# A change to a kernel

A Trainium2 kernel in Tile for eight cores. Each change is traced through the code before it is run; then its result is given, and at the end why.

## The inputs

From the reference program:

~~~python
kernel_name = 'mk_adaln_d1_jaxref_r8_0d29f3'
_drawn_inputs = setup_float32
def setup_float32(seed: int=0):
    np.random.seed(seed)
    _w = jnp.asarray
    def _L0_attn_setup():
        import jax, jax.numpy as jnp
        import numpy as np
        EPS = 1.1920929e-07
        def _rms(x):
            return x * jax.lax.rsqrt(jnp.mean(x * x, axis=-1, keepdims=True) + EPS)
        key = jax.random.key(0)
        k0, k1, k2, k3 = jax.random.split(key, 4)
        B, S, D, DFF = (4, 256, 256, 1024)
        x = jax.random.normal(k0, (B, S, D), dtype=jnp.float32)
        w_qkv = jax.random.normal(k1, (3 * D, D), dtype=jnp.float32) * 0.02
        w_swiglu = jax.random.normal(k2, (2 * DFF, D), dtype=jnp.float32) * 0.02
        w_out = jax.random.normal(k3, (D, DFF), dtype=jnp.float32) * 0.02
        return {'x': x, 'w_qkv': w_qkv, 'w_swiglu': w_swiglu, 'w_out': w_out}
    _L0_attn_in = _L0_attn_setup()
    def _L0_ffn_setup():
        import jax, jax.numpy as jnp
        import numpy as np
        DIM_IN = 256
        DIM_HIDDEN = 1024
        key = jax.random.key(0)
        k_x, k_g, k_u, k_d = jax.random.split(key, 4)
        s_in = 1.0 / np.sqrt(DIM_IN)
        s_hid = 1.0 / np.sqrt(DIM_HIDDEN)
        x = jax.random.normal(k_x, (4, 256, DIM_IN), dtype=jnp.float32)
        w_gate = jax.random.uniform(k_g, (DIM_HIDDEN, DIM_IN), jnp.float32, -s_in, s_in)
        w_up = jax.random.uniform(k_u, (DIM_HIDDEN, DIM_IN), jnp.float32, -s_in, s_in)
        w_down = jax.random.uniform(k_d, (DIM_IN, DIM_HIDDEN), jnp.float32, -s_hid, s_hid)
        return {'x': x, 'w_gate': w_gate, 'w_up': w_up, 'w_down': w_down}
    _L0_ffn_in = _L0_ffn_setup()
    _L0_c = _w((lambda *s: np.random.randn(*s).astype(np.float32) * 0.05)(1, 256))
    _L0_wmod = _w((lambda *s: np.random.randn(*s).astype(np.float32) * 0.05)(256, 6 * 256) * 256 ** (-0.5))
    _d = {'L0_attn_x': _L0_attn_in['x'], 'L0_attn_w_qkv': _L0_attn_in['w_qkv'], 'L0_attn_w_swiglu': _L0_attn_in['w_swiglu'], 'L0_attn_w_out': _L0_attn_in['w_out'], 'L0_ffn_w_gate': _L0_ffn_in['w_gate'], 'L0_ffn_w_up': _L0_ffn_in['w_up'], 'L0_ffn_w_down': _L0_ffn_in['w_down'], 'L0_c': _L0_c, 'L0_wmod': _L0_wmod}
    _x0 = _d['L0_attn_x']
    _d['L0_attn_x'] = jax.random.normal(jax.random.fold_in(jax.random.key(0), 1), (1, 2048, 256), dtype=_x0.dtype)
    del _x0
    return _d
def setup_float32(seed=0):
    import zlib
    import numpy as np
    out = dict(_drawn_inputs(seed))
    spreads = {}
    factors = {'L0_attn_w_qkv': 8.0,
     'L0_attn_w_swiglu': 8.0,
     'L0_attn_w_out': 8.0,
     'L0_ffn_w_gate': 8.0,
     'L0_ffn_w_up': 8.0,
     'L0_ffn_w_down': 8.0}
    for name, (base, spread) in spreads.items():
        noise = np.random.default_rng([zlib.crc32(name.encode()), seed]).standard_normal(out[name].shape)
        drawn = base * np.exp(spread * noise) if base else spread * noise
        out[name] = jnp.asarray(drawn.astype(out[name].dtype))
    for name, factor in factors.items():
        out[name] = (out[name] * factor).astype(out[name].dtype)
    return out
def setup_inputs():
    return {k: jnp.asarray(v).astype(jnp.bfloat16) for k, v in setup_float32(0).items()}
~~~

## The kernel

This version passes the check below.

~~~python
import concourse.bass as bass
from concourse import mybir
from concourse.libnrt import PhysicalAddress, logical_to_physical_core_id
from concourse.kernels.custom_comms.operand import get_peer_info
F32 = mybir.dt.float32
BF = mybir.dt.bfloat16
ALU = mybir.AluOpType
AF = mybir.ActivationFunctionType
ET = mybir.EngineType
CORES = 8
P = 128
D = 256
H = 1024
RMS_EPS = 1.1920929e-07
LN_EPS = 1e-05
GROUP = [list(range(CORES))]
ALL = ("core_a", "core_b", "hbm")
PIECES = ((0, 0, 128), (1, 0, 64), (1, 64, 128))
def input_shard_spec():
    return {
        "L0_attn_x": (None, ALL, None),
        "L0_attn_w_swiglu": (ALL, None),
        "L0_attn_w_out": (None, ALL),
        "L0_ffn_w_gate": (ALL, None),
        "L0_ffn_w_up": (ALL, None),
        "L0_ffn_w_down": (None, ALL),
    }
def _to_rank0(arm):
    base = arm.logical - arm.logical % CORES
    at = lambda r: PhysicalAddress.from_phys(
        logical_to_physical_core_id(base + r, arm.node_id_4) % 128, node_id=arm.node_id_4
    )
    return arm.logical % CORES, at
def kernel(tc, ins, outs):
    nc = tc.nc
    pe, act, dve, pool, sp = nc.tensor, nc.scalar, nc.vector, nc.gpsimd, nc.sync
    x_d = ins["L0_attn_x"]
    out = outs[0]
    with (
        tc.sbuf_pool(name="sb", bufs=1) as sb,
        tc.psum_pool(name="ps", bufs=1) as ps,
        tc.manual_schedule(engines={ET.PE, ET.Activation, ET.DVE}),
    ):
        def S(name, shape, dt=F32):
            return sb.tile(shape, dt, name=name)
        def B(i, name, shape, dt=F32):
            return ps.tile(list(shape), dt, name=name, tag=f"b{i}", bufs=1)
        x = S("x", [P, 2, D], BF)
        c_sb = S("c_sb", [P, 2], BF)
        wqkv = S("wqkv", [P, 6, D], BF)
        wqkv_v = ins["L0_attn_w_qkv"].rearrange("(c p) d -> p c d", p=P)
        wmod_v = ins["L0_wmod"].rearrange("(p k) (s c) -> p k s c", k=2, s=6)
        wmod_a = S("wmod_a", [P, 2, 2, D], BF)
        wmod_g = S("wmod_g", [P, 2, 2, D], BF)
        wmod_b = S("wmod_b", [P, 2, 2, D], BF)
        wsw = S("wsw", [P, 2, D], BF)
        wsh = S("wsh", [P, 4, D], BF)
        sp.dma_start(out=x[:], in_=x_d[0].rearrange("(t p) d -> p t d", p=P))
        sp.dma_start(out=wqkv[:, 2:6], in_=wqkv_v[:, 2:6])
        act.dma_start(out=c_sb[:], in_=ins["L0_c"][0].rearrange("(p k) -> p k", k=2))
        act.dma_start(out=wmod_a[:], in_=wmod_v[:, :, 0:2])
        act.preload_act_table_set("natural_log_exp_and_others")
        sp.dma_start(out=wsw[:], in_=ins["L0_attn_w_swiglu"].rearrange("(i p) d -> p i d", p=P))
        sp.dma_start(out=wqkv[:, 0:2], in_=wqkv_v[:, 0:2])
        sp.dma_start(out=wmod_g[:], in_=wmod_v[:, :, 2:6:3])
        for i, w in ((0, "attn_w_out"), (3, "ffn_w_down")):
            sp.dma_start(
                out=wsh[:, i, :].rearrange("p (k f) -> p k f", k=2),
                in_=ins[f"L0_{w}"].rearrange("(k p) f -> p k f", k=2),
            )
        sp.dma_start(out=wsh[:, 1, :], in_=ins["L0_ffn_w_gate"][:, :])
        sp.dma_start(out=wsh[:, 2, :], in_=ins["L0_ffn_w_up"][:, :])
        sp.dma_start(out=wmod_b[:], in_=wmod_v[:, :, 3:5])
        ones = S("ones", [P, P], BF)
        dve.memset(ones[:], 1.0)
        warm_rhs = S("warm_rhs", [P, 512], BF)
        dve.memset(warm_rhs[:], 0.0)
        ident = S("ident", [P, P], BF)
        pool.affine_select(
            out=ident[:], in_=ones[:], pattern=[[-1, P]], compare_op=ALU.is_equal, fill=0.0, base=0, channel_multiplier=1
        )
        eps_ln = S("eps_ln", [P, 1])
        pool.memset(eps_ln[:], LN_EPS)
        neg_half = S("neg_half", [P, 2])
        pool.memset(neg_half[:], -0.5)
        tri = S("tri", [P, 2 * P], BF)
        pool.affine_select(
            out=tri[:, 0:P], in_=ones[:], pattern=[[1, P]], compare_op=ALU.is_ge, fill=0.0, base=0, channel_multiplier=-1
        )
        pool.memset(tri[:, P : 2 * P], 1.0)
        plus_a = S("plus_a", [P, 4])
        pool.memset(plus_a[:, 0:2], 0.0)
        pool.memset(plus_a[:, 2:4], 1.0)
        allt = S("allt", [P, CORES + 1, 4])
        pool.memset(allt[:, CORES, 0:2], 0.0)
        pool.memset(allt[:, CORES, 2:4], 1e-06)
        below = S("below", [P, CORES, CORES + 1])
        pool.memset(below[:], 1.0)
        pool.affine_select(
            out=below[:, :, 0:CORES],
            in_=below[:, :, 0:CORES],
            pattern=[[1, CORES], [-1, CORES]],
            compare_op=ALU.is_gt,
            fill=0.0,
            base=0,
            channel_multiplier=0,
        )
        pid = pool.partition_id()
        before = S("before", [P, 1, CORES + 1])
        pool.tensor_copy(before[:], below[:, bass.ds(pid, 1), :])
        warm_ps = B(6, "warm_ps", [P, 512])
        def warm(n, cols=512, dst=None):
            for _ in range(n):
                pe.matmul(
                    (warm_ps if dst is None else dst)[:, 0:cols],
                    lhsT=ones[:],
                    rhs=warm_rhs[:, 0:cols],
                    start=True,
                    stop=True,
                )
        def copy(eng, o, i):
            if eng is dve:
                dve.tensor_copy(o, i)
            else:
                act.activation(o, i, AF.Copy)
        def mod_cols(m, w, sc):
            for i in range(4):
                for k in range(2):
                    pe.matmul(
                        m[:, i : i + 1],
                        lhsT=w[:, k, i // 2, (i % 2) * P : (i % 2 + 1) * P],
                        rhs=sc[:, k : k + 1],
                        start=k == 0,
                        stop=k == 1,
                    )
        warm(6)
        st = S("st", [P, 2, 6])
        mv = S("mv", [P, 2, 2])
        lnv = S("lnv", [P, 2])
        rstd = S("rstd", [P, 2])
        xn = S("xn", [P, 2, D], BF)
        cc_ = S("cc_", [P, 2])
        th = S("th", [P, 2])
        sc1 = S("sc1", [P, 2])
        sc2 = S("sc2", [P, 2])
        sc = S("sc", [P, 2], BF)
        def xnorm(t):
            dve.tensor_scalar(xn[:, t, :], x[:, t, :], mv[:, t, 0:1], rstd[:, t : t + 1], ALU.subtract, ALU.mult)
        dve.bn_stats(st[:, 0, :], x[:, 0, :])
        dve.tensor_scalar(cc_[:], c_sb[:], -80.0, None, ALU.max)
        dve.bn_aggr(mv[:, 0, :], st[:, 0, :])
        dve.bn_stats(st[:, 1, :], x[:, 1, :])
        dve.bn_aggr(mv[:, 1, :], st[:, 1, :])
        act.activation(th[:], cc_[:], AF.Exp, scale=-1.0)
        act.activation(lnv[:, 0:1], mv[:, 0, 1:2], AF.Ln, bias=eps_ln[:])
        act.activation(rstd[:, 0:1], lnv[:, 0:1], AF.Exp, scale=-0.5)
        act.activation(lnv[:, 1:2], mv[:, 1, 1:2], AF.Ln, bias=eps_ln[:])
        act.activation(rstd[:, 1:2], lnv[:, 1:2], AF.Exp, scale=-0.5)
        dve.tensor_scalar(sc1[:], th[:], 1.0, None, ALU.add)
        xnorm(0)
        dve.reciprocal(sc2[:], sc1[:])
        dve.tensor_tensor(sc[:], sc2[:], c_sb[:], ALU.mult)
        xnorm(1)
        wqkvT = S("wqkvT", [P, 2, 3 * D], BF)
        wT_ps = []
        def wkv_T(k):
            w_ps = B(k, f"wkv_ps{k}", [P, 4, P], BF)
            wT_ps.append(w_ps)
            for c in range(4):
                pe.transpose(w_ps[:, c, :], wqkv[:, 2 + c, k * P : (k + 1) * P], ident[:])
        wkv_T(0)
        xT_ps = [B(2 + j, f"xT_ps{j}", [P, 2 * P], BF) for j in range(2)]
        m_ps = B(7, "m_ps", [P, 4])
        for t in range(2):
            for j in range(2):
                pe.transpose(xT_ps[j][:, t * P : (t + 1) * P], xn[:, t, j * P : (j + 1) * P], ident[:])
            if t == 0:
                mod_cols(m_ps, wmod_a, sc)
        wkv_T(1)
        copy(act, wqkvT[:, 0, D : 3 * D], wT_ps[0][:].rearrange("p c m -> p (c m)"))
        mod_a = S("mod_a", [P, 4])
        dve.tensor_tensor(mod_a[:], m_ps[:], plus_a[:], ALU.add)
        hT = S("hT", [P, 2, 2 * P], BF)
        dve.tensor_scalar(hT[:, 0, :], xT_ps[0][:], mod_a[:, 2:3], mod_a[:, 0:1], ALU.mult, ALU.add)
        act.activation(hT[:, 1, :], xT_ps[1][:], AF.Identity, scale=mod_a[:, 3:4], bias=mod_a[:, 1:2])
        copy(dve, wqkvT[:, 1, D : 3 * D], wT_ps[1][:].rearrange("p c m -> p (c m)"))
        sw_ps = B(5, "sw_ps", [P, 4, P], BF)
        for i in range(2):
            for k in range(2):
                pe.transpose(sw_ps[:, 2 * i + k, :], wsw[:, i, k * P : (k + 1) * P], ident[:])
        sw = S("sw", [P, 4, P], BF)
        copy(dve, sw[:].rearrange("p c m -> p (c m)"), sw_ps[:].rearrange("p c m -> p (c m)"))
        swall = S("swall", [P, CORES, 4, P], BF)
        woall = S("woall", [P, CORES, 2, P], BF)
        wall = S("wall", [P, CORES, 6, P], BF)
        recv = [S(f"recv{i}", [P, CORES - 1, D], BF) for i in range(2)]
        cc_cm = tc.collective(
            replica_groups=GROUP,
            shared_outs=[allt[:, 0:CORES], swall[:], woall[:], wall[:], recv[0][:], recv[1][:]],
            sems=4 + len(PIECES),
        )
        cc = cc_cm.__enter__()
        inc_s = cc.remote_dma_broadcast_einops(swall[:], sw[:], remote_sem=cc.sems[2], repeat="R p c f -> S p R c f")
        hsq = S("hsq", [P, 2, 2 * P], BF)
        dve.tensor_tensor(hsq[:], hT[:], hT[:], ALU.mult)
        kk = [B((4, 6)[t], f"kk{t}", [P, D]) for t in range(2)]
        vv = B(5, "vv", [P, 2, D])
        def proj(dst, t, lo):
            for j in range(2):
                pe.matmul(
                    dst,
                    lhsT=hT[:, j, t * P : (t + 1) * P],
                    rhs=wqkvT[:, j, lo : lo + D],
                    start=j == 0,
                    stop=j == 1,
                )
        for t in range(2):
            proj(kk[t][:], t, D)
        wq_ps = B(2, "wq_ps", [P, 2, 2, P], BF)
        for k in range(2):
            for c in range(2):
                pe.transpose(wq_ps[:, k, c, :], wqkv[:, c, k * P : (k + 1) * P], ident[:])
        mh = B(3, "mh", [P, 2])
        for t in range(2):
            for j in range(2):
                pe.matmul(
                    mh[:, t : t + 1], lhsT=hsq[:, j, t * P : (t + 1) * P], rhs=ones[:, 0:1], start=j == 0, stop=j == 1
                )
        for t in range(2):
            proj(vv[:, t, :], t, 2 * D)
        et = S("et", [P, 2])
        lir = S("lir", [P, 2])
        r = S("r", [P, 2])
        li = S("li", [P, 2])
        lo_ = S("lo_", [P, 2])
        rk = S("rk", [P, 2])
        scr = S("scr", [P, D], BF)
        ss = S("ss", [P, 4])
        for t in range(2):
            act.activation(scr[:], kk[t][:], AF.Square, accum_out=ss[:, t : t + 1])
        dve.tensor_scalar(et[:], mh[:], RMS_EPS / D, RMS_EPS * RMS_EPS, ALU.mult, ALU.add)
        dve.tensor_scalar(lir[:], mh[:], 1.0 / D, RMS_EPS, ALU.mult, ALU.add)
        pool.tensor_tensor(r[:], lir[:], neg_half[:], ALU.pow)
        for t in range(2):
            dve.tensor_scalar(li[:, t : t + 1], ss[:, t : t + 1], 1.0 / D, et[:, t : t + 1], ALU.mult, ALU.add)
        for t in range(2):
            act.activation(lo_[:, t : t + 1], li[:, t : t + 1], AF.Ln)
        for t in range(2):
            act.activation(rk[:, t : t + 1], lo_[:, t : t + 1], AF.Exp, scale=-0.5)
        dve.tensor_scalar(
            wqkvT[:, :, 0:D].rearrange("p k (c m) -> p k c m", c=2), wq_ps[:], -1.0, None, ALU.mult
        )
        mg_ps = B(7, "mg_ps", [P, 4])
        mod_cols(mg_ps, wmod_g, sc)
        mg = S("mg", [P, 4])
        sgn = S("sgn", [P, 4])
        gabs = S("gabs", [P, 4])
        gate = S("gate", [P, 4])
        dve.tensor_copy(mg[:], mg_ps[:])
        pool.tensor_scalar(sgn[:], mg[:], 0.0, 2.0, ALU.is_ge, ALU.mult)
        pool.tensor_scalar(sgn[:], sgn[:], -1.0, None, ALU.add)
        pool.tensor_tensor(gabs[:], sgn[:], mg[:], ALU.mult)
        pool.tensor_scalar(gabs[:], gabs[:], 0.25, None, ALU.max)
        pool.tensor_tensor(gate[:], gabs[:], sgn[:], ALU.mult)
        q_ps = B(0, "q_ps", [P, 2, D])
        for t in range(2):
            proj(q_ps[:, t, :], t, 0)
        vw = [S(f"vw{t}", [P, 2 * D], BF) for t in range(2)]
        tot = S("tot", [P, 4])
        for t in range(2):
            act.activation(vw[t][:, D : 2 * D], kk[t][:], AF.Exp, scale=rk[:, t : t + 1])
            dve.scalar_tensor_tensor(
                vw[t][:, 0:D], vv[:, t, :], r[:, t : t + 1], vw[t][:, D : 2 * D], ALU.mult, ALU.mult
            )
        tw_ps = B(3, "tw_ps", [P, 2])
        tv_ps = B(7, "tv_ps", [P, 2])
        for dst, lo in ((tw_ps, D), (tv_ps, 0)):
            for j in range(2):
                f = slice(lo + j * P, lo + (j + 1) * P)
                for t in range(2):
                    pe.matmul(dst[:, j : j + 1], lhsT=vw[t][:, f], rhs=ones[:, 0:1], start=t == 0, stop=t == 1)
        for t in range(2):
            act.activation(scr[:], q_ps[:, t, :], AF.Square, accum_out=ss[:, 2 + t : 3 + t])
        dve.tensor_copy(tot[:, 2:4], tw_ps[:])
        for i, lo in ((0, 0), (3, 2)):
            for k in range(2):
                dve.tensor_scalar(
                    wsh[:, i, k * P : (k + 1) * P],
                    wsh[:, i, k * P : (k + 1) * P],
                    gate[:, lo + k : lo + k + 1],
                    None,
                    ALU.mult,
                )
            if i == 0:
                dve.tensor_copy(tot[:, 0:2], tv_ps[:])
        inc = cc.remote_dma_broadcast_einops(allt[:, 0:CORES], tot[:], remote_sem=cc.sems[0], repeat="R p f -> S p R f")
        cc.wait_inc(cc.sems[0], inc, acquire=[allt[:]])
        cc.wait_inc(cc.sems[2], inc_s, acquire=[swall[:]])
        e = S("e", [P, 2, D], BF)
        lq = S("lq", [P, 2])
        liq = S("liq", [P, 2])
        rq = S("rq", [P, 2])
        dve.scalar_tensor_tensor(liq[:], ss[:, 2:4], 1.0 / D, et[:], ALU.mult, ALU.add)
        sh_ps = B(1, "sh_ps", [P, 8, P], BF)
        for i in range(4):
            for k in range(2):
                pe.transpose(sh_ps[:, 2 * i + k, :], wsh[:, i, k * P : (k + 1) * P], ident[:])
        sho = S("sho", [P, 2, P], BF)
        copy(dve, sho[:].rearrange("p c m -> p (c m)"), sh_ps[:, 0:2].rearrange("p c m -> p (c m)"))
        inc_o = cc.remote_dma_broadcast_einops(woall[:], sho[:], remote_sem=cc.sems[3], repeat="R p c f -> S p R c f")
        shf = S("shf", [P, 6, P], BF)
        copy(dve, shf[:].rearrange("p c m -> p (c m)"), sh_ps[:, 2:8].rearrange("p c m -> p (c m)"))
        inc_w = cc.remote_dma_broadcast_einops(wall[:], shf[:], remote_sem=cc.sems[1], repeat="R p c f -> S p R c f")
        act.activation(lq[:], liq[:], AF.Ln)
        act.activation(rq[:], lq[:], AF.Exp, scale=-0.5)
        cw = B(4, "cw", [P, 2, 2 * P])
        ckv = B(5, "ckv", [P, 2, 2 * P])
        e_ps = B(2, "e_ps", [P, 2, 2 * P], BF)
        def cumsum(dst, lo):
            for j in range(2):
                f = slice(lo + j * P, lo + (j + 1) * P)
                pe.matmul(dst[:, j, 0:P], lhsT=vw[0][:, f], rhs=tri[:, 0:P], start=True, stop=True)
                pe.matmul(dst[:, j, P : 2 * P], lhsT=vw[0][:, f], rhs=tri[:, P : 2 * P], start=True, stop=False)
                pe.matmul(dst[:, j, P : 2 * P], lhsT=vw[1][:, f], rhs=tri[:, 0:P], start=False, stop=True)
        def e_T(t):
            act.activation(e[:, t, :], q_ps[:, t, :], AF.Exp, scale=rq[:, t : t + 1])
            for j in range(2):
                pe.transpose(e_ps[:, j, t * P : (t + 1) * P], e[:, t, j * P : (j + 1) * P], ident[:])
        cumsum(cw, D)
        cumsum(ckv, 0)
        e_T(0)
        mb_ps = B(7, "mb_ps", [P, 4])
        mod_cols(mb_ps, wmod_b, sc)
        e_T(1)
        ope = S("ope", [P, 2, 2 * P], BF)
        dve.tensor_scalar(ope[:], e_ps[:], 1.0, None, ALU.add)
        mod_b = S("mod_b", [P, 4])
        dga = S("dga", [P, 2, P], BF)
        for k in range(2):
            dve.tensor_scalar(dga[:, k, :], ident[:], gate[:, k : k + 1], None, ALU.mult)
        dve.tensor_tensor(mod_b[:], mb_ps[:], plus_a[:], ALU.add)
        warm2 = B(0, "warm2", [P, 512])
        warm(1, 512, warm2)
        den = S("den", [P, 2, 2 * P])
        lden = S("lden", [P, 2, 2 * P])
        rden = S("rden", [P, 2, 2 * P])
        yT = S("yT", [P, 2, 2 * P], BF)
        parts = S("parts", [P, 4, CORES + 1])
        carry = S("carry", [P, 4])
        dve.tensor_tensor(
            parts[:], allt[:].rearrange("p r f -> p f r"), before[:].to_broadcast([P, 4, CORES + 1]), ALU.mult
        )
        dve.tensor_reduce(carry[:], parts[:], mybir.AxisListType.X, ALU.add)
        warm(2, 512, warm2)
        for t in range(2):
            ts = slice(t * P, (t + 1) * P)
            for j in range(2):
                dve.scalar_tensor_tensor(
                    den[:, j, ts], cw[:, j, ts], carry[:, 2 + j : 3 + j], ope[:, j, ts], ALU.add, ALU.mult
                )
        for j in range(2):
            act.activation(lden[:, j, 0:P], den[:, j, 0:P], AF.Ln)
        for j in range(2):
            act.activation(rden[:, j, 0:P], lden[:, j, 0:P], AF.Exp, scale=-1.0)
        act.activation(lden[:, :, P : 2 * P], den[:, :, P : 2 * P], AF.Ln)
        act.activation(rden[:, :, P : 2 * P], lden[:, :, P : 2 * P], AF.Exp, scale=-1.0)
        for t in range(2):
            ts = slice(t * P, (t + 1) * P)
            for j in range(2):
                dve.scalar_tensor_tensor(
                    yT[:, j, ts], ckv[:, j, ts], carry[:, j : j + 1], rden[:, j, ts], ALU.add, ALU.mult
                )
        silu_w = S("silu_w", [1, 1])
        act.activation(silu_w[:], rden[0:1, 1, 2 * P - 1 : 2 * P], AF.Silu)
        def up_gate(a, lo, hi, t, banks, inT, gW, uW, late=False):
            n = hi - lo
            g_ps = B(banks[0], "g_ps", [P, n, P])
            u_ps = B(banks[1], "u_ps", [P, n, P])
            for dst, wT in ((g_ps, gW), (u_ps, uW)):
                for c in range(n):
                    for k in range(2):
                        pe.matmul(
                            dst[:, c, :],
                            lhsT=wT(lo + c, k),
                            rhs=inT[:, k, t * P : (t + 1) * P],
                            start=k == 0,
                            stop=k == 1,
                        )
            s = sb.tile([P, 4, P], BF, name="s", tag="s", bufs=4)
            act.activation(s[:, 0:n, :], g_ps[:], AF.Silu)
            mult = lambda: dve.tensor_tensor(a[:, lo:hi, :], u_ps[:], s[:, 0:n, :], ALU.mult)
            if late:
                return mult
            mult()
        sg_w = lambda ch, k: swall[:, 4 + ch // 2, ch % 2 * 2 + k, :]
        su_w = lambda ch, k: swall[:, ch // 2, ch % 2 * 2 + k, :]
        fg_w = lambda ch, k: wall[:, ch, k, :]
        fu_w = lambda ch, k: wall[:, ch, 2 + k, :]
        A, Z = (0, 1), (2, 6)
        h2T = S("h2T", [P, 2, 2 * P], BF)
        a = [S(f"a{t}", [P, 8, P], BF) for t in range(2)]
        b = [S(f"b{t}", [P, 8, P], BF) for t in range(2)]
        res = [S(f"res{t}", [P, D], BF) for t in range(2)]
        x2 = [S(f"x2_{t}", [P, D]) for t in range(2)]
        xn2 = [S(f"xn2_{t}", [P, D], BF) for t in range(2)]
        o = {}
        d = {}
        def attn_mm(t, half):
            if half == 0:
                o[t] = B((3, 7)[t], f"o{t}", [P, D])
                pe.matmul(o[t][:], lhsT=ident[:], rhs=x[:, t, :], start=True, stop=False)
                for j in range(2):
                    pe.matmul(
                        o[t][:, j * P : (j + 1) * P],
                        lhsT=hT[:, j, t * P : (t + 1) * P],
                        rhs=dga[:, j, :],
                        start=False,
                        stop=False,
                    )
            for ch in range(half * 4, half * 4 + 4):
                pe.matmul(o[t][:], lhsT=a[t][:, ch, :], rhs=woall[:, ch, :, :].rearrange("p k f -> p (k f)"), start=False, stop=ch == 7)
        def ln2_stats(t):
            st2 = S(f"st2_{t}", [P, 6])
            mv2 = S(f"mv2_{t}", [P, 2])
            dve.bn_stats(st2[:], o[t][:])
            dve.bn_aggr(mv2[:], st2[:])
            ve = S(f"ve_{t}", [P, 1])
            dve.tensor_scalar(ve[:], mv2[:, 1:2], LN_EPS, None, ALU.add)
            rs = S(f"rs_{t}", [P, 1])
            pool.tensor_tensor(rs[:], ve[:], neg_half[:, 0:1], ALU.pow)
            return mv2, rs
        def ln2_norm(t, mv2, rs):
            dve.tensor_scalar(xn2[t][:], x2[t][:], mv2[:, 0:1], rs[:], ALU.subtract, ALU.mult)
        x2_ps = {}
        def ln2_T(t, step):
            for j in range(2):
                if step == 0:
                    x2_ps[j] = B((4, 5)[j], f"x2_ps{t}{j}", [P, P], BF)
                    pe.transpose(x2_ps[j][:], xn2[t][:, j * P : (j + 1) * P], ident[:])
                    continue
                dst = h2T[:, j, t * P : (t + 1) * P]
                if j:
                    dve.tensor_scalar(dst, x2_ps[j][:], mod_b[:, 3:4], mod_b[:, 1:2], ALU.mult, ALU.add)
                else:
                    act.activation(dst, x2_ps[j][:], AF.Identity, scale=mod_b[:, 2:3], bias=mod_b[:, 0:1])
        def ffn_mm(t, lo, hi):
            if lo == 0:
                d[t] = B((3, 7)[t], f"d{t}", [P, D])
            for ch in range(lo, hi):
                pe.matmul(
                    d[t][:],
                    lhsT=b[t][:, ch, :],
                    rhs=wall[:, ch, 4:6, :].rearrange("p k f -> p (k f)"),
                    start=ch == 0,
                    stop=ch == 7,
                )
        up_gate(a[0], 0, 4, 0, A, yT, sg_w, su_w)
        up_gate(a[0], 4, 8, 0, Z, yT, sg_w, su_w)
        up_gate(a[1], 0, 4, 1, (4, 5), yT, sg_w, su_w)
        cc.wait_inc(cc.sems[3], inc_o, acquire=[woall[:]])
        attn_mm(0, 0)
        attn_mm(0, 1)
        l0 = ln2_stats(0)
        up_gate(a[1], 4, 8, 1, A, yT, sg_w, su_w)
        copy(act, x2[0][:], o[0][:])
        attn_mm(1, 0)
        ln2_norm(0, *l0)
        attn_mm(1, 1)
        ln2_T(0, 0)
        ln2_T(0, 1)
        l1 = ln2_stats(1)
        copy(act, x2[1][:], o[1][:])
        cc.wait_inc(cc.sems[1], inc_w, acquire=[wall[:]])
        f00 = up_gate(b[0], 0, 4, 0, A, h2T, fg_w, fu_w, late=True)
        ln2_norm(1, *l1)
        f00()
        up_gate(b[0], 4, 8, 0, Z, h2T, fg_w, fu_w)
        ln2_T(1, 0)
        ln2_T(1, 1)
        ffn_mm(0, 0, 4)
        ffn_mm(0, 4, 8)
        dve.tensor_tensor(res[0][:], d[0][:], x2[0][:], ALU.add)
        up_gate(b[1], 0, 4, 1, A, h2T, fg_w, fu_w)
        up_gate(b[1], 4, 6, 1, Z, h2T, fg_w, fu_w)
        up_gate(b[1], 6, 8, 1, (4, 5), h2T, fg_w, fu_w)
        ffn_mm(1, 0, 4)
        ffn_mm(1, 4, 6)
        ffn_mm(1, 6, 8)
        dve.tensor_tensor(res[1][:], d[1][:], x2[1][:], ALU.add)
        out_v = out[0].rearrange("(r t p) d -> t p r d", t=2, p=P)
        for t in range(2):
            act.dma_start(out=out_v[t, :, 0, :], in_=res[t][:])
        for arm in tc.SwitchCoreId([ET.Pool, ET.SP], n=128):
            rank, at = _to_rank0(arm)
            if rank:
                peer = get_peer_info(arm.pa, at(0))
                for i, (t, lo, hi) in enumerate(PIECES):
                    cc.remote_dma(
                        recv[t][lo:hi, rank - 1, :],
                        res[t][lo:hi, :],
                        remote_sem=cc.sems[4 + i],
                        pid=peer.peer_pid,
                        routing_id=peer.peer_routing_id,
                        dma_engine_mask=peer.peer_dma_mask,
                    )
            else:
                n = sum(get_peer_info(at(q), arm.pa).peer_dma_mask.bit_count() for q in range(1, CORES))
                for i, (t, lo, hi) in enumerate(PIECES):
                    cc.wait_inc(cc.sems[4 + i], n, acquire=[recv[t][lo:hi]])
                    sp.dma_start(out=out_v[t, lo:hi, 1:, :], in_=recv[t][lo:hi])
        cc_cm.__exit__(None, None, None)
~~~

## The check

Each version is built for the chip and then run in the instruction-level simulator with its race detector on. The run must end, and the outputs must be finite and agree with the reference within bounds. A version can fail by a data race, a semaphore race, a deadlock, NaN or inf, wrong values, a read of memory that it has not written, or a refusal by the build. The simulator fills memory that was never written with NaN and refuses most reads of bytes that still belong to an earlier tile. Tile gives a tile its slot at its first write; tiles of one tag take their slots in the order in which the code first writes them, while other ready work may be reordered; a deadlock over slots is found when the kernel is built. The race detector takes semaphore waits and drains, with what follows from them, as order. Queue order serves between TensorE's matmuls and transposes, except in the row-tile case below; on another engine it does not order a compute instruction's write after an earlier compute instruction's read, whatever the distance. It also counts as data races, when nothing orders them, two engines on one PSUM bank and 32-partition quadrant, reads included; two matmuls from different row tiles of one tiling mode into one bank and quadrant; and two Pool instructions in which different Q7 cores both read or both write the same 16 partitions, the cores being counted from each operand's start partition. A wait on an engine's compute instruction covers its earlier compute instructions. Most reads of SBUF or PSUM bytes last written under another tensor's name are refused, padding included.

## Change 1, to the kernel above

~~~diff
--- before.py
+++ after.py
@@ -91,14 +91,13 @@
         plus_a = S("plus_a", [P, 4])
         pool.memset(plus_a[:, 0:2], 0.0)
         pool.memset(plus_a[:, 2:4], 1.0)
-        allt = S("allt", [P, CORES + 1, 4])
-        pool.memset(allt[:, CORES, 0:2], 0.0)
-        pool.memset(allt[:, CORES, 2:4], 1e-06)
-        below = S("below", [P, CORES, CORES + 1])
-        pool.memset(below[:], 1.0)
+        allt = S("allt", [P, CORES, 4])
+        ones8 = S("ones8", [P, CORES, CORES])
+        pool.memset(ones8[:], 1.0)
+        below = S("below", [P, CORES, CORES])
         pool.affine_select(
-            out=below[:, :, 0:CORES],
-            in_=below[:, :, 0:CORES],
+            out=below[:],
+            in_=ones8[:],
             pattern=[[1, CORES], [-1, CORES]],
             compare_op=ALU.is_gt,
             fill=0.0,
@@ -106,7 +105,7 @@
             channel_multiplier=0,
         )
         pid = pool.partition_id()
-        before = S("before", [P, 1, CORES + 1])
+        before = S("before", [P, 1, CORES])
         pool.tensor_copy(before[:], below[:, bass.ds(pid, 1), :])
         warm_ps = B(6, "warm_ps", [P, 512])
         def warm(n, cols=512, dst=None):
@@ -196,7 +195,7 @@
         recv = [S(f"recv{i}", [P, CORES - 1, D], BF) for i in range(2)]
         cc_cm = tc.collective(
             replica_groups=GROUP,
-            shared_outs=[allt[:, 0:CORES], swall[:], woall[:], wall[:], recv[0][:], recv[1][:]],
+            shared_outs=[allt[:], swall[:], woall[:], wall[:], recv[0][:], recv[1][:]],
             sems=4 + len(PIECES),
         )
         cc = cc_cm.__enter__()
@@ -293,7 +292,7 @@
                 )
             if i == 0:
                 dve.tensor_copy(tot[:, 0:2], tv_ps[:])
-        inc = cc.remote_dma_broadcast_einops(allt[:, 0:CORES], tot[:], remote_sem=cc.sems[0], repeat="R p f -> S p R f")
+        inc = cc.remote_dma_broadcast_einops(allt[:], tot[:], remote_sem=cc.sems[0], repeat="R p f -> S p R f")
         cc.wait_inc(cc.sems[0], inc, acquire=[allt[:]])
         cc.wait_inc(cc.sems[2], inc_s, acquire=[swall[:]])
         e = S("e", [P, 2, D], BF)
@@ -326,38 +325,48 @@
             act.activation(e[:, t, :], q_ps[:, t, :], AF.Exp, scale=rq[:, t : t + 1])
             for j in range(2):
                 pe.transpose(e_ps[:, j, t * P : (t + 1) * P], e[:, t, j * P : (j + 1) * P], ident[:])
+        ope = S("ope", [P, 2, 2 * P], BF)
+        def ope_(t):
+            ts = slice(t * P, (t + 1) * P)
+            dve.tensor_scalar(ope[:, :, ts], e_ps[:, :, ts], 1.0, None, ALU.add)
         cumsum(cw, D)
         cumsum(ckv, 0)
         e_T(0)
+        ope_(0)
         mb_ps = B(7, "mb_ps", [P, 4])
         mod_cols(mb_ps, wmod_b, sc)
         e_T(1)
-        ope = S("ope", [P, 2, 2 * P], BF)
-        dve.tensor_scalar(ope[:], e_ps[:], 1.0, None, ALU.add)
-        mod_b = S("mod_b", [P, 4])
-        dga = S("dga", [P, 2, P], BF)
-        for k in range(2):
-            dve.tensor_scalar(dga[:, k, :], ident[:], gate[:, k : k + 1], None, ALU.mult)
-        dve.tensor_tensor(mod_b[:], mb_ps[:], plus_a[:], ALU.add)
+        ope_(1)
         warm2 = B(0, "warm2", [P, 512])
         warm(1, 512, warm2)
         den = S("den", [P, 2, 2 * P])
         lden = S("lden", [P, 2, 2 * P])
         rden = S("rden", [P, 2, 2 * P])
         yT = S("yT", [P, 2, 2 * P], BF)
-        parts = S("parts", [P, 4, CORES + 1])
         carry = S("carry", [P, 4])
-        dve.tensor_tensor(
-            parts[:], allt[:].rearrange("p r f -> p f r"), before[:].to_broadcast([P, 4, CORES + 1]), ALU.mult
-        )
-        dve.tensor_reduce(carry[:], parts[:], mybir.AxisListType.X, ALU.add)
-        warm(2, 512, warm2)
+        parts = S("parts", [P, 4, CORES])
+        def carries(i):
+            dve.tensor_tensor_reduce(
+                out=parts[:, i, :],
+                in0=allt[:, :, i],
+                in1=before[:, 0, :],
+                scale=1.0,
+                scalar=1e-06 if i >= 2 else 0.0,
+                op0=ALU.mult,
+                op1=ALU.add,
+                accum_out=carry[:, i : i + 1],
+            )
+        carries(2)
+        carries(3)
+        warm(4, 512, warm2)
         for t in range(2):
             ts = slice(t * P, (t + 1) * P)
             for j in range(2):
                 dve.scalar_tensor_tensor(
                     den[:, j, ts], cw[:, j, ts], carry[:, 2 + j : 3 + j], ope[:, j, ts], ALU.add, ALU.mult
                 )
+        carries(0)
+        carries(1)
         for j in range(2):
             act.activation(lden[:, j, 0:P], den[:, j, 0:P], AF.Ln)
         for j in range(2):
@@ -370,25 +379,32 @@
                 dve.scalar_tensor_tensor(
                     yT[:, j, ts], ckv[:, j, ts], carry[:, j : j + 1], rden[:, j, ts], ALU.add, ALU.mult
                 )
+        mod_b = S("mod_b", [P, 4])
+        dga = S("dga", [P, 2, P], BF)
+        for k in range(2):
+            dve.tensor_scalar(dga[:, k, :], ident[:], gate[:, k : k + 1], None, ALU.mult)
+        dve.tensor_tensor(mod_b[:], mb_ps[:], plus_a[:], ALU.add)
         silu_w = S("silu_w", [1, 1])
         act.activation(silu_w[:], rden[0:1, 1, 2 * P - 1 : 2 * P], AF.Silu)
+        def mm_T(dst, wT, lo, n, inT, t):
+            for c in range(n):
+                for k in range(2):
+                    pe.matmul(
+                        dst[:, c, :], lhsT=wT(lo + c, k), rhs=inT[:, k, t * P : (t + 1) * P], start=k == 0, stop=k == 1
+                    )
+        def gate_half(bank, lo, hi, t, inT, gW):
+            g_ps = B(bank, "g_ps", [P, hi - lo, P])
+            mm_T(g_ps, gW, lo, hi - lo, inT, t)
+            s = sb.tile([P, 4, P], BF, name="s", tag="s", bufs=4)
+            act.activation(s[:, 0 : hi - lo, :], g_ps[:], AF.Silu)
+            return s
+        def up_half(a, bank, lo, hi, t, inT, uW, s):
+            u_ps = B(bank, "u_ps", [P, hi - lo, P])
+            mm_T(u_ps, uW, lo, hi - lo, inT, t)
+            return lambda: dve.tensor_tensor(a[:, lo:hi, :], u_ps[:], s[:, 0 : hi - lo, :], ALU.mult)
         def up_gate(a, lo, hi, t, banks, inT, gW, uW, late=False):
-            n = hi - lo
-            g_ps = B(banks[0], "g_ps", [P, n, P])
-            u_ps = B(banks[1], "u_ps", [P, n, P])
-            for dst, wT in ((g_ps, gW), (u_ps, uW)):
-                for c in range(n):
-                    for k in range(2):
-                        pe.matmul(
-                            dst[:, c, :],
-                            lhsT=wT(lo + c, k),
-                            rhs=inT[:, k, t * P : (t + 1) * P],
-                            start=k == 0,
-                            stop=k == 1,
-                        )
-            s = sb.tile([P, 4, P], BF, name="s", tag="s", bufs=4)
-            act.activation(s[:, 0:n, :], g_ps[:], AF.Silu)
-            mult = lambda: dve.tensor_tensor(a[:, lo:hi, :], u_ps[:], s[:, 0:n, :], ALU.mult)
+            s = gate_half(banks[0], lo, hi, t, inT, gW)
+            mult = up_half(a, banks[1], lo, hi, t, inT, uW, s)
             if late:
                 return mult
             mult()
@@ -405,29 +421,27 @@
         xn2 = [S(f"xn2_{t}", [P, D], BF) for t in range(2)]
         o = {}
         d = {}
-        def attn_mm(t, half):
-            if half == 0:
-                o[t] = B((3, 7)[t], f"o{t}", [P, D])
-                pe.matmul(o[t][:], lhsT=ident[:], rhs=x[:, t, :], start=True, stop=False)
-                for j in range(2):
-                    pe.matmul(
-                        o[t][:, j * P : (j + 1) * P],
-                        lhsT=hT[:, j, t * P : (t + 1) * P],
-                        rhs=dga[:, j, :],
-                        start=False,
-                        stop=False,
-                    )
-            for ch in range(half * 4, half * 4 + 4):
+        def attn_x(t):
+            o[t] = B((3, 7)[t], f"o{t}", [P, D])
+            pe.matmul(o[t][:], lhsT=ident[:], rhs=x[:, t, :], start=True, stop=False)
+            for j in range(2):
+                pe.matmul(
+                    o[t][:, j * P : (j + 1) * P],
+                    lhsT=hT[:, j, t * P : (t + 1) * P],
+                    rhs=dga[:, j, :],
+                    start=False,
+                    stop=False,
+                )
+        def attn_mm(t, lo, hi):
+            for ch in range(lo, hi):
                 pe.matmul(o[t][:], lhsT=a[t][:, ch, :], rhs=woall[:, ch, :, :].rearrange("p k f -> p (k f)"), start=False, stop=ch == 7)
         def ln2_stats(t):
             st2 = S(f"st2_{t}", [P, 6])
             mv2 = S(f"mv2_{t}", [P, 2])
             dve.bn_stats(st2[:], o[t][:])
             dve.bn_aggr(mv2[:], st2[:])
-            ve = S(f"ve_{t}", [P, 1])
-            dve.tensor_scalar(ve[:], mv2[:, 1:2], LN_EPS, None, ALU.add)
             rs = S(f"rs_{t}", [P, 1])
-            pool.tensor_tensor(rs[:], ve[:], neg_half[:, 0:1], ALU.pow)
+            pool.tensor_scalar(rs[:], mv2[:, 1:2], LN_EPS, -0.5, ALU.add, ALU.pow)
             return mv2, rs
         def ln2_norm(t, mv2, rs):
             dve.tensor_scalar(xn2[t][:], x2[t][:], mv2[:, 0:1], rs[:], ALU.subtract, ALU.mult)
@@ -455,18 +469,23 @@
                     stop=ch == 7,
                 )
         up_gate(a[0], 0, 4, 0, A, yT, sg_w, su_w)
-        up_gate(a[0], 4, 8, 0, Z, yT, sg_w, su_w)
-        up_gate(a[1], 0, 4, 1, (4, 5), yT, sg_w, su_w)
+        up_gate(a[0], 4, 6, 0, Z, yT, sg_w, su_w)
+        up_gate(a[0], 6, 8, 0, (4, 5), yT, sg_w, su_w)
+        s10 = gate_half(0, 0, 4, 1, yT, sg_w)
         cc.wait_inc(cc.sems[3], inc_o, acquire=[woall[:]])
-        attn_mm(0, 0)
-        attn_mm(0, 1)
+        attn_x(0)
+        attn_x(1)
+        attn_mm(0, 0, 8)
         l0 = ln2_stats(0)
-        up_gate(a[1], 4, 8, 1, A, yT, sg_w, su_w)
         copy(act, x2[0][:], o[0][:])
-        attn_mm(1, 0)
+        up_half(a[1], 1, 0, 4, 1, yT, su_w, s10)()
+        s11 = gate_half(2, 4, 8, 1, yT, sg_w)
+        m11 = up_half(a[1], 6, 4, 8, 1, yT, su_w, s11)
         ln2_norm(0, *l0)
-        attn_mm(1, 1)
+        m11()
+        attn_mm(1, 0, 4)
         ln2_T(0, 0)
+        attn_mm(1, 4, 8)
         ln2_T(0, 1)
         l1 = ln2_stats(1)
         copy(act, x2[1][:], o[1][:])
~~~

### Trace

1. The diff hunk by hunk.
- `allt` shrinks to [P, 8, 4] and loses its pad row. `ones8` [P, 8, 8] is new. `below` and `before` lose their last column.
- `shared_outs` and the broadcast name `allt[:]` instead of `allt[:, 0:CORES]`.
- `ope` becomes two calls `ope_(0)`, `ope_(1)` around `e_T(1)` (bank 2). `dga` and `mod_b` move below `yT` (bank 7 is held longer).
- The carries become four `dve.tensor_tensor_reduce` calls, with 0 and 1 issued after `den`; the second `warm` goes from 2 to 4 matmuls (bank 0).
- `up_gate` splits into `gate_half`/`up_half`; tag `s` is now allocated before the up matmuls.
- `attn_x` is split out of `attn_mm`; `ln2_stats` uses one Pool `tensor_scalar`.
- The attention order changes: a[0] runs in pieces 0-4, 4-6 and 6-8, while a[1] has its gate and up halves separated.

2. Is every byte of `below`, `before` and `allt` written before it is read? `pool.memset(ones8[:], 1.0)` fills all 64 elements, and `affine_select` writes all of `below[:]` with 1 where i − j > 0. `before` copies row `pid`: for pid 0 all zeros, for pid 3 ones at j = 0..2, for pid 7 ones at j = 0..6. `allt` has no local write left, but its 8 rows are all written by the broadcast (`R p f -> S p R f`, 8 ranks), and `cc.wait_inc(cc.sems[0], inc, acquire=[allt[:]])` comes before the carries. `swall` is likewise first written remotely under its own name. All 128 bytes per partition are covered, so no stale row remains.

3. Do the carries keep their value? Before, column 8 of `before` was 1 and `allt` row 8 held 0 or 1e-06, so carry = sum + 0 or sum + 1e-06. Now for i = 0, 1 the seed `scalar` is 0.0, and for i = 2, 3 it is 1e-06, with `op0` mult and `op1` add. On that reading core 0 gets 0 and 1e-06 and core 7 the sum of ranks 0..6 plus the seed: the same. Operands are [P, 8] fp32 with a step of 4 in `allt`, [P, 8] in `before`, [P, 8] fp32 `out` in `parts`, and [P, 1] fp32 `accum_out`. Both tensor inputs start at partition 0, so the hazard in the Trainium skill's VectorE page about inputs in different quadrants is absent. Everything accumulates in fp32. The Trainium skill does not describe this instruction's seed; the argument names support the reading.

4. Is `carry` ready where it is used? `den` reads columns 2 and 3, written by `carries(2)` and `carries(3)` just above. `yT` reads 0 and 1, written by `carries(0)` and `carries(1)` after `den`. The read-after-write on DVE is a tracked tile dependency, so Tile emits the wait. The `parts` rows are disjoint, one per i.

5. Does `ope_(0)` collide in bank 2? `e_ps` is 2·256·2 = 1024 bytes, one bank. `ope_(0)` reads columns 0-127 of each j on DVE while PE's `e_T(1)` writes columns 128-255: disjoint bytes, same bank and quadrants. The PSUM page of the Trainium skill says any such overlap of two engines collides. Both accesses are on one tile, however, and Tile serializes same-bank pairs of two engines within a tensor, so `e_T(1)`'s transposes wait for `ope_(0)`. `ope_(0)` itself needs only `e_T(0)`, so no cycle forms. The later transposes clear status bits, not data, and the read of the first half is already done.

6. Does holding `mb_ps` longer block bank 7? The next tenant is `o[1]`, first written in `attn_x(1)`. `mod_b` is read out on DVE after `yT` and before any `a[0]` multiply. PE reaches `attn_x(1)` after the a[0] matmuls, which need only `yT` and `swall`. DVE can therefore reach `mod_b` without anything later from PE. `dga` sits just before it, ready for `attn_x(0)`. Bank 3's earlier `tw_ps` was copied to `tot` long before.

7. Slots of `s`, 4 buffers. First writes: a0 0-4, a0 4-6, a0 6-8, s10 take four slots; s11 is the fifth and needs the first a0 multiply done, which precedes on DVE and waits for nothing from s11. The FFN's first `s` is the sixth and needs the a0 4-6 multiply. The two-chunk pieces write `s[:, 0:2]` and read exactly that.

8. PSUM tenants, run by hand.
- Bank 0: `q_ps`, `warm2`, g a0 0-4, g s10; the last waits for the first silu only.
- Bank 1: `sh_ps`, u a0 0-4, u a1 0-4; freed by the first DVE multiply.
- Banks 2 and 6: `e_ps` (2) and `kk[1]` (6), then a0 4-6, then s11 and m11.
- Banks 4 and 5: `cw`, `ckv`, a0 6-8, then `x2_ps`. `cw` ends at `den`, `ckv` at `yT`.

Each release comes earlier in its engine's order than what waits for it.

9. Can the in-order engines lock? PE: a0 matmuls, g s10, `attn_x(0)`, `attn_x(1)`, `attn_mm(0, 0, 8)`, u a1 0-4, g and u a1 4-8, `attn_mm(1, 0, 4)`, transposes, `attn_mm(1, 4, 8)`. DVE: three a0 multiplies, `bn_stats`, `bn_aggr`, multiply s10, `ln2_norm(0)`, `m11()`. ACT: three silus, s10, copy of `o[0]`, s11. `ln2_norm(0)` needs the ACT copy and Pool's `rs`, both depending on `attn_mm(0)` and the statistics. `attn_mm(1, 0, 4)` needs the s10 multiply, and `ln2_T(0, 0)` needs `ln2_norm(0)`. All edges point backwards. The ACT copy and DVE `bn_stats` both read bank 3, but on one tile, which Tile serializes.

10. Does opening o[1] early break accumulation? The groups for `o[0]` (bank 3) and `o[1]` (bank 7) are open together, in different banks. The matmuls between use banks 0, 1, 2, 6 and the transposes banks 4 and 5. No start flag touches bank 7 until ch == 7 stops the group.

11. Pool's `tensor_scalar(rs, mv2[:, 1:2], LN_EPS, -0.5, ALU.add, ALU.pow)` computes (var + eps)^−0.5, equal to the old pair. Its operands are SBUF, and Pool already runs two-scalar `tensor_scalar` and `pow` separately here. The Trainium skill does not say whether they combine; nothing printed forbids it. `below` from `ones8` stays on the same partitions, hence the same Q7 cores.

12. Weighing: no printed line orders anything into a cycle, leaves bytes unwritten or changes a sum. The riskiest new access is `ope_(0)` against `e_T(1)` in bank 2, closed by both naming the one tile `e_ps`. The remaining doubt is the seeded reduction and Pool's fused `pow`. The forecast is a pass.

Verdict before the run: it passes the check (chance of passing: 79 in 100).

### Result

The version was refused by the build.

~~~text
AssertionError: tensor_scalar on nc.gpsimd: op0=add and op1=pow must each be one of bypass, add, subtract, mult, max, min, is_equal, is_gt, is_ge, is_le, is_lt, the Pool engine's TENSOR_SCALAR op set (neuron-cc: NCC_IXCG966 "Instruction engine check failed (Pool)"; a bit-vector op pair is a Vector-engine-only form there, NCC_IBIR766). not_equal and the bit-vector ops run on nc.vector.tensor_scalar; divide, pow, mod and abs_max on neither engine's tensor_scalar
~~~

## Trying a fix

The message refuses a `tensor_scalar` on `nc.gpsimd` whose op0 is add and op1 is pow: pow is outside the op set that it lists for Pool, and it adds that neither engine's `tensor_scalar` takes pow. The one printed line with that pair is in `ln2_stats`, `pool.tensor_scalar(rs[:], mv2[:, 1:2], LN_EPS, -0.5, ALU.add, ALU.pow)`, which change 1 put in place of a DVE add and a Pool `tensor_tensor` pow. Moving it to DVE would be refused too. A repair has to add `LN_EPS` in a permitted op and raise to -0.5 by `tensor_tensor`, as `r` does with `neg_half`. Doing both on Pool keeps the add off DVE, as the change wanted. No other printed `tensor_scalar` uses pow; the Pool ones use is_ge, mult, add and max.

~~~diff
--- before.py
+++ after.py
@@ -442,5 +442,7 @@
             dve.bn_aggr(mv2[:], st2[:])
             rs = S(f"rs_{t}", [P, 1])
-            pool.tensor_scalar(rs[:], mv2[:, 1:2], LN_EPS, -0.5, ALU.add, ALU.pow)
+            ve = S(f"ve_{t}", [P, 1])
+            pool.tensor_scalar(ve[:], mv2[:, 1:2], LN_EPS, None, ALU.add)
+            pool.tensor_tensor(rs[:], ve[:], neg_half[:, 0:1], ALU.pow)
             return mv2, rs
         def ln2_norm(t, mv2, rs):
~~~

Both Pool forms already occur in the passing kernel: the add on `sgn`, the pow on `ve` and `neg_half[:, 0:1]`. `ve` is a tracked tile read from the same partitions by the same Q7 cores, and costs 4 bytes per partition of data in each of two tiles. The value stays (var + eps)^-0.5. The refusal came while the code was being traced, so later checks may still show a second fault: the seed of `tensor_tensor_reduce`, or the new order of PSUM tenants. Neither shows a conflict on reading. Chance of passing: 77 in 100.

The patched version passed the check.

The run confirms that the split form builds and that the patched version passes the check; it was not run on a chip. The patch cures the fault with no order beyond what the data needs, and gives up only the single-instruction form. "A repair has to" raise to -0.5 "by `tensor_tensor`" is too strong: ScalarE's `AF.Ln` and `AF.Exp` with `scale=-0.5`, as for `rstd`, is another route. The add could also return to DVE.

## Why change 1 failed

The rule comes from the build's own message: an operator is legal per engine and per instruction form, so `pow` in Pool's `tensor_tensor` says nothing of its `tensor_scalar`. Before the change these lines were protected because `ln2_stats` added `LN_EPS` in a `tensor_scalar` and took the power in a `tensor_tensor`, with the exponent read from `neg_half`.

On a chip. The build refuses this version, so no program exists and nothing reaches a chip.

The trace in hindsight. Step 11 went wrong. It met the line and closed it with "Pool already runs two-scalar `tensor_scalar` and `pow` separately here" and "nothing printed forbids it". That assumed an operator legal in one instruction form is legal in another, and closed on the absence of a rule. Step 10 also lists a bank wrongly: the gate matmuls of `s10` in bank 0 are issued before `attn_x(0)`, so the matmuls between the opening and the end of `o[1]` use banks 1, 2 and 6, besides `o[0]`'s bank 3. Its conclusion about bank 7 is not touched.

The printed code gave a warning. In the kernel before the change, both uses of `ALU.pow` are `tensor_tensor` against `neg_half`, a tile filled with -0.5 for that purpose. This pointed at the restriction without proving it. Step 12 did name "Pool's fused `pow`" as a remaining doubt, yet forecast a pass.

The seeded reduction of step 3, step 12's other doubt, and the bank 2 accesses of step 5 are kept in the patched version, which passed. So are the slots and orders of steps 7 to 10.

To carry over. When a change moves an operator to another instruction form or another engine, by fusing two instructions or otherwise, check it against the set of that form on that engine. A use of `pow` in a Pool `tensor_tensor` does not make it legal in a `tensor_scalar`.
